# Adaptive-layernorm block with linear attention and a routed mixture of experts

A Trainium2 kernel in raw Bass, and a series of changes to it. Each change is traced through the code, then its result is given.

The kernel walks the tokens in units of two 128-token tiles, and `pipeline` runs each engine's step as Python prologue units, a `Fori` loop of two units a trip, and epilogue units. The first phase normalises `x_sb`, transposes it through PSUM, modulates it, splits it into high and low float32r halves, forms q, k and v, and sums the key-value products. The second phase applies attention from `q_sb` through `bank[0]`, adds it to `x_sb`, normalises again, routes, and runs eight gated experts. Semaphores order the engines: in the steps a producer increments once or a few times per unit, and nearly every wait there names a count derived from the unit by `u.count`. Several buffers have two uses; the last 16 tiles of `q_sb`, for example, hold the raw expert weights until `feature_map` writes q there.

## The inputs

The reference program's inputs, by name, type and shape:

~~~text
L0_attn_x: float32 [2, 2048, 256]
L0_attn_Wq: float32 [256, 256]
L0_attn_bq: float32 [256]
L0_attn_Wk: float32 [256, 256]
L0_attn_bk: float32 [256]
L0_attn_Wv: float32 [256, 256]
L0_attn_bv: float32 [256]
L0_attn_Wo: float32 [256, 256]
L0_attn_bo: float32 [256]
L0_ffn_w1: float32 [8, 256, 128]
L0_ffn_b1: float32 [8, 128]
L0_ffn_w2: float32 [8, 128, 256]
L0_ffn_b2: float32 [8, 256]
L0_ffn_centroids: float32 [8, 256]
L0_ffn_w_route: float32 [8, 256]
L0_c: float32 [2, 256]
L0_wmod: float32 [256, 1536]
~~~

## The kernel

This version passes the check below. Parts that the changes do not touch are left out, as marked.

~~~python
import concourse.bass as bass
from concourse import mybir
from contextlib import ExitStack
F32 = mybir.dt.float32
F32R = mybir.dt.float32r
ALU = mybir.AluOpType
ACT = mybir.ActivationFunctionType
AXX = mybir.AxisListType.X
P = 128
LN_EPS = 1e-5
DEN_EPS = 1e-6
NORM_EPS2 = 1e-24
GATE_MIN = 0.25
class Unit:
    def __init__(self, it, h, n_units, per_batch):
        self.it, self.h, self.n_units, self.per_batch = it, h, n_units, per_batch
    def plus(self, d):
        k = self.h + d
        return Unit(self.it + k // 2 if k // 2 else self.it, k % 2, self.n_units, self.per_batch)
    def __bool__(self):
        return not isinstance(self.it, int) or 0 <= 2 * self.it + self.h < self.n_units
    def count(self, n=1, c=0):
        return self.it * (2 * n) + (self.h * n + c)
    def tile(self, t):
        return self.it * 4 + (2 * self.h + t)
    def batch(self):
        return self.it // (self.per_batch // 2)
def wait(eng, sem, value):
    if isinstance(value, int) and value <= 0:
        return
    eng.wait_ge(sem, value)
N_SMALL = 9
def adaln_block(nc, x, wqkvT, bqk, bvT, woT, bo, w1, b1T, w2, b2, routeT, cT, wmod, out):
    S, E = x.shape
    B = cT.shape[1]
    NE, _, HID = w1.shape
    NC = E // P
    NT = S // P
    NU = NT // 2
    UPB = NU // B
    D = 16
    NH = E // D
    assert NC == 2 and HID == P and NE == 8 and UPB % 2 == 0
    NP = NE // 2
    ctx = ExitStack()
    with ctx:
        def sb(name, shape, dt=F32):
            return ctx.enter_context(nc.sbuf_tensor(name, shape, dt))
        def sem(name):
            return ctx.enter_context(nc.semaphore(name))
        def unit(u):
            return Unit(u // 2, u % 2, NU, UPB)
        def pipeline(eng, step, start, loop_from, loop_to):
            for u in range(start, loop_from):
                step(unit(u))
            with eng.Fori(loop_from // 2, loop_to // 2) as it:
                for h in range(2):
                    step(Unit(it, h, NU, UPB))
            for u in range(loop_to, NU):
                step(unit(u))
        x_sb = sb("x_sb", [P, NT, E])
        q_sb = sb("q_sb", [P, NT, E])
        ident = sb("ident", [P, P])
        ones_f = sb("ones_f", [P, P])
        ones_r = sb("ones_r", [P, P], F32R)
        head_mask = sb("head_mask", [P, P])
        sel = sb("sel", [P, NE, P], F32R)
        minus_half = sb("minus_half", [P, NE])
        c_sb = sb("c_sb", [P, NC, B])
        c_exp = sb("c_exp", [P, NC, B])
        c_den = sb("c_den", [P, NC, B])
        c_rec = sb("c_rec", [P, NC, B])
        c_silu = sb("c_silu", [P, NC, B])
        c_rep = sb("c_rep", [P, NC, B, P])
        early = sb("early", [P, NC * 6 * E])
        wmod_sb = early[:, :].rearrange("p (c n) -> p c n", c=NC)
        prod = early[:, 0:2 * E].rearrange("p (t e) -> p t e", t=2)
        mod_col = sb("mod_col", [P, 4, B])
        mod_row = sb("mod_row", [P, B, 4, E])
        gate_sign, gate_abs, gate_size = (q_sb[:, 10 + i, :] for i in range(3))
        wm_raw = sb("wm_raw", [P, NC * 3 * E])
        wm_hi = sb("wm_hi", [P, NC * 3 * E], F32R)
        wm_lo = sb("wm_lo", [P, NC * 3 * E], F32R)
        wqkv_raw, wqkv_hi, wqkv_lo = (m[:, :].rearrange("p (c n) -> p c n", c=NC) for m in (wm_raw, wm_hi, wm_lo))
        m_f, m_hi, m_lo = (m[:, 0:B * NC * E].rearrange("p (b c n) -> p b c n", b=B, c=NC)
                           for m in (wm_raw, wm_hi, wm_lo))
        qz_hi, qz_lo = (m[:, B * NC * E:].rearrange("p (c n) -> p c n", c=NC) for m in (wm_hi, wm_lo))
        early_q = q_sb[:, 0:10, :].rearrange("p t e -> p (t e)")
        bqk_raw = early_q[0:33, 0:2 * E]
        bqk_t = early_q[0:33, 2 * E:4 * E].bitcast(F32R)
        bo_raw = early_q[0:33, 4 * E:5 * E]
        bo_g = early_q[0:33, 5 * E:7 * E].rearrange("p (b e) -> p b e", b=B)
        bo_t = early_q[0:33, 7 * E:9 * E].bitcast(F32R).rearrange("p (b e) -> p b e", b=B)
        b2_raw = early_q[0:2 * NE, 9 * E:10 * E]
        bqk_r = sb("bqk_r", [P, 2 * E], F32R)
        bv_sb = sb("bv_sb", [P, NC])
        wo_sb = sb("wo_sb", [P, NC, E])
        bo_r = sb("bo_r", [P, B, E], F32R)
        w_raw = q_sb[:, NT - 2 * NE:NT, :]
        w1_raw = w_raw[:, 0:NE, :].rearrange("p (c g) (k j) -> p c (g k) j", c=NC, k=E // HID)
        w2_raw = w_raw[:, NE:2 * NE, :]
        w_hi = sb("w_hi", [P, 2 * NE, E], F32R)
        w_lo = sb("w_lo", [P, 2 * NE, E], F32R)
        w1_hi, w1_lo = (m[:, 0:NE, :].rearrange("p (c g) (k j) -> p c (g k) j", c=NC, k=E // HID) for m in (w_hi, w_lo))
        w2_hi, w2_lo = (m[:, NE:2 * NE, :] for m in (w_hi, w_lo))
        b1_sb = sb("b1_sb", [P, NE])
        b2_hi = sb("b2_hi", [P, E], F32R)
        b2_lo = sb("b2_lo", [P, E], F32R)
        route_raw = sb("route_raw", [P, NC, 2 * NE])
        route_hi = sb("route_hi", [P, NC, 2 * NE], F32R)
        route_lo = sb("route_lo", [P, NC, 2 * NE], F32R)
        cent_sq = sb("cent_sq", [P, NC, NE])
        cent_n2 = sb("cent_n2", [P, NE])
        cent_rn = sb("cent_rn", [P, NE])
        stats = sb("stats", [P, 2, 2, 6])
        mv = sb("mv", [P, 2, 2, 2])
        var_eps = sb("var_eps", [P, 2, 2])
        neg_mean = sb("neg_mean", [P, 2, 2])
# ... lines 119 to 160 left out
        bank = [ctx.enter_context(nc.psum_tensor(f"bank{i}", [P, 512], F32)) for i in range(8)]
# ... lines 162 to 183 left out
        o_prod = sem("o_prod"); o_den = sem("o_den"); o_z = sem("o_z"); o_qz = sem("o_qz"); o_tp = sem("o_tp")
        o_hi = sem("o_hi"); o_lo = sem("o_lo"); o_y = sem("o_y"); o_x1 = sem("o_x1")
        e_st = sem("e_st"); e_stats = sem("e_stats"); e_rstd = sem("e_rstd"); e_xc = sem("e_xc")
        e_h = sem("e_h"); e_sq = sem("e_sq"); e_n2 = sem("e_n2"); e_rn = sem("e_rn")
# ... lines 188 to 192 left out
        e_hhi = sem("e_hhi"); e_hlo = sem("e_hlo"); e_f2 = sem("e_f2"); e_yg = sem("e_yg"); e_y = sem("e_y"); e_gfs = sem("e_gfs")
        met_v = sem("met_v"); met_g = sem("met_g"); met_t = sem("met_t")
        def wait_alone(eng, met, on, value):
            wait(eng, on, value)
            if not isinstance(value, int):
                eng.sem_inc(met, 1)
        block = ctx.enter_context(nc.Block())
        @block.sync
        def _(sp):
            def load_x(it, h):
                t = it * 4 + 2 * h
                wait(sp, x_in[h], it * 16)
                sp.dma_start(x_sb[:, bass.ds(t, 2), :], x_tiles[:, bass.ds(t, 2), :]).then_inc(x_in[h], 16)
# ... lines 206 to 216 left out
            def store(u):
                wait(sp, e_y, u.count(1, 1))
                sp.dma_start(out_tiles[:, bass.ds(u.tile(0), 2), :],
                             x_sb[:, bass.ds(u.tile(0), 2), :]).then_inc(y_out[u.h], 16)
# ... lines 221 to 224 left out
        def _(pool):
# ... lines 226 to 246 left out
            def rstd_a(u):
                h = u.h
                wait(pool, a_stats, u.count(1, 1))
                wait(pool, a_xn, u.count(1, -1))
                gp.tensor_tensor(rstd[:, h, :], var_eps[:, h, :], minus_half[:, 0:2], ALU.pow).then_inc(a_pow, 1)
                wait(pool, a_pow, u.count(1, 1))
                gp.tensor_tensor(neg_mr[:, h, :], neg_mean[:, h, :], rstd[:, h, :], ALU.mult).then_inc(a_rstd, 1)
            def split_lo(u):
                h = u.h
                wait(pool, a_hi, u.count(1, 1))
                wait(pool, a_v, u.count(1, -1))
                gp.tensor_tensor(tr_lo[:, h, :, :], tr_f[:, h, :, :], tr_hi[:, h, :, :].bitcast(F32), ALU.subtract)\
                  .then_inc(a_lo, 1)
            def add_ksum(u):
                b = u.batch()
                for t in range(2):
                    wait(pool, a_fm, u.count(2, t + 1))
                    wait_alone(pool, met_g, a_kst, u.count(2, t + 1))
                    add = gp.tensor_tensor(k_sum[:, b, :], k_sum[:, b, :], k_sb[:, u.h, t, :], ALU.add)
                    add.then_inc(a_kst, 1)
            def step_a(u):
                if u.plus(1):
                    split_lo(u.plus(1))
                if u.plus(2):
                    rstd_a(u.plus(2))
                if u.plus(-1):
                    add_ksum(u.plus(-1))
            u0 = unit(0)
            rstd_a(u0)
            rstd_a(u0.plus(1))
            split_lo(u0)
            pipeline(gp, step_a, 0, 2, NU - 2)
            add_ksum(unit(NU - 1))
            pool.wait_ge(cent_n2_ready, 1)
            gp.tensor_tensor(cent_rn[:, :], cent_n2[:, :], minus_half[:, :], ALU.pow).then_inc(cent_ready, 1)
            def make_prod(u):
                if isinstance(u.it, int):
                    pool.wait_ge(f_ksrow, B)
                wait_alone(pool, met_g, o_z, u.count(1, 0))
                gp.tensor_tensor(prod[:, :, :], q_sb[:, bass.ds(u.tile(0), 2), :],
                                 ksum_row[:, bass.ds(u.batch(), 1), :].to_broadcast([P, 2, E]),
                                 ALU.mult).then_inc(o_prod, 1)
            def make_qz(u):
                wait(pool, o_z, u.count(1, 1))
                wait_alone(pool, met_g, o_tp, u.count(1, 0))
                q4 = q_sb[:, bass.ds(u.tile(0), 2), :].rearrange("p t (h d) -> p (t h) d", d=D)
                n4 = qz[:, :, :].rearrange("p t (h d) -> p (t h) d", d=D)
                z4 = z[:, :, :].rearrange("p t (h o) -> p (t h) o", o=1).to_broadcast([P, 2 * NH, D])
                gp.tensor_tensor(n4, q4, z4, ALU.mult).then_inc(o_qz, 1)
            def rstd_e(u):
                wait(pool, e_stats, u.count(1, 1))
                wait(pool, e_h, u.count(1, -1))
                gp.tensor_tensor(rstd[:, u.h, :], var_eps[:, u.h, :], minus_half[:, 0:2], ALU.pow)\
                  .then_inc(e_rstd, 1)
            def norm_e(u):
                wait(pool, e_n2, u.count(1, 1))
                wait(pool, e_gnat, u.count(1, -1))
                gp.tensor_tensor(h_rn[:, u.h, :], h_n2c[:, u.h, :], minus_half[:, 0:2], ALU.pow)\
                  .then_inc(e_rn, 1)
            def lo_e(u, p):
                s = p % 2
                wait(pool, e_hhi, u.count(NP, p + 1))
                wait(pool, e_f2, u.count(NP, p - 1))
                gp.tensor_tensor(hid_lo[:, s, :, :], hid_g[:, s, :, :], hid_hi[:, s, :, :].bitcast(F32),
                                 ALU.subtract).then_inc(e_hlo, 1)
            def add_experts(u):
                wait_alone(pool, met_g, e_yg, u.count(1, 1))
                xt = x_sb[:, bass.ds(u.tile(0), 2), :]
                gp.tensor_tensor(xt, xt, y_g[:, :, :], ALU.add).then_inc(e_y, 1)
            def step_e(u):
                if u.plus(4):
                    make_prod(u.plus(4))
                if u:
                    lo_e(u, 0)
                if u.plus(-1):
                    add_experts(u.plus(-1))
                if u.plus(1):
                    norm_e(u.plus(1))
                if u:
                    lo_e(u, 1)
                if u.plus(4):
                    make_qz(u.plus(4))
                if u:
                    lo_e(u, 2)
                if u.plus(3):
                    rstd_e(u.plus(3))
                if u:
                    lo_e(u, 3)
            pipeline(gp, step_e, -4, 2, NU - 4)
            add_experts(unit(NU - 1))
        @block.scalar
        def _(act):
            ac = nc.scalar
            act.dma_start(c_sb[:, :, :], cT.rearrange("(c p) b -> p c b", p=P)).then_inc(d_c, 16)
            act.dma_start(wmod_sb[:, :, :], wmod.rearrange("(c p) n -> p c n", p=P)).then_inc(d_wmod, 16)
            small = [(bqk_raw[0:1, :], bqk), (bqk_raw[32:33, :], bqk), (bo_raw[0:1, :], bo), (bo_raw[32:33, :], bo),
                     (bv_sb[:, :], bvT), (b1_sb[:, :], b1T), (b2_raw[0:NE, :], b2), (b2_raw[NE:2 * NE, :], b2),
                     (route_raw[:, :, :], routeT.rearrange("(c p) n -> p c n", p=P))]
            assert len(small) == N_SMALL
            for to, of in small:
                act.dma_start(to, of).then_inc(d_small, 16)
            act.dma_start(wo_sb[:, :, :], woT.rearrange("(c p) n -> p c n", p=P)).then_inc(d_wo, 16)
            act.wait_ge(d_c, 16)
            ac.activation(c_exp[:, :, :], c_sb[:, :, :], ACT.Exp, scale=-1.0).then_inc(c_exp_ready, 1)
            def normalise(u):
                wait(act, a_rstd, u.count(1, 1))
                wait(act, a_tp, u.count(1, -1))
                for t in range(2):
                    last = ac.activation(nat[:, u.h, t, :], x_sb[:, u.tile(t), :], ACT.Identity,
                                         bias=neg_mr[:, u.h, t:t + 1], scale=rstd[:, u.h, t:t + 1])
                last.then_inc(a_xn, 1)
            def modulate(u, b):
                wait(act, a_tp, u.count(1, 1))
                wait(act, a_lo, u.count(1, -1))
                tp = bank[u.h][:, :].rearrange(chunks, c=NC)
                for c in range(NC):
                    last = ac.activation(tr_f[:, u.h, c, :], tp[:, c, :], ACT.Identity,
                                         bias=mod_col[:, c, b:b + 1] if isinstance(b, int) else mod_col[:, c, bass.ds(b, 1)],
                                         scale=mod_col[:, 2 + c, b:b + 1] if isinstance(b, int) else mod_col[:, 2 + c, bass.ds(b, 1)])
                last.then_inc(a_hf, 1)
            def negative_part(u, t):
                wait(act, a_qk, u.count(2, t + 1))
                ac.activation(e_sb[:, t, :], bank[2 + t][:, :], ACT.Relu, scale=-1.0).then_inc(a_neg, 1)
            def exp_qk(u, t):
                wait(act, a_neg, u.count(2, t + 1))
                ac.activation(e_sb[:, t, :], e_sb[:, t, :], ACT.Exp, scale=-1.0).then_inc(a_exp, 1)
            def keep_v(u):
                wait(act, a_v, u.count(1, 1))
                wait(act, a_kv, u.count(1, -1))
                ac.activation(v_sb[:, u.h, :, :].rearrange("p t e -> p (t e)"), bank[4 + u.h][:, :], ACT.Copy)\
                  .then_inc(a_vs, 1)
            def step_a(u):
                if u.plus(1):
                    modulate(u.plus(1), u.plus(1).batch())
                negative_part(u, 0)
                if u.plus(2):
                    normalise(u.plus(2))
                exp_qk(u, 0)
                negative_part(u, 1)
                exp_qk(u, 1)
                keep_v(u)
            u0 = unit(0)
            normalise(u0)
            act.wait_ge(modcol_ready, 1)
            modulate(u0, 0)
            normalise(u0.plus(1))
            pipeline(ac, step_a, 0, 2, NU - 2)
            def hi_o(u):
                wait(act, o_tp, u.count(1, 1))
                wait(act, o_y, u.count(1, 0))
                ac.activation(qz_hi.rearrange("p c n -> p (c n)"), bank[0][:, :], ACT.Copy).then_inc(o_hi, 1)
            def square(u):
                wait(act, e_h, u.count(1, 1))
                wait(act, e_n2, u.count(1, -1))
                for t in range(2):
                    wait(act, e_sq, u.count(2, t))
                    ac.activation(sq[:, :], nat[:, u.h, t, :], ACT.Square,
                                  accum_out=h_n2[:, u.h, t:t + 1]).then_inc(e_sq, 1)
            def hi_e(u):
                wait(act, e_tp, u.count(1, 1))
                wait(act, e_f1, u.count(NP, -NP))
                ac.activation(tr_hi[:, u.h, :, :].rearrange("p c n -> p (c n)"), bank[0][:, :], ACT.Copy)\
                  .then_inc(e_hi, 1)
            def keep_logits(u):
                wait(act, e_route, u.count(1, 1))
                ac.activation(lg_t[:, :], bank[1][0:2 * NE, 0:2 * P], ACT.Copy).then_inc(e_lgs, 1)
            def exp_gates(u):
                wait(act, e_shift, u.count(1, 1))
                ac.activation(g_exp[:, :, :], shifted[:, :, :], ACT.Exp).then_inc(e_gexp, 1)
            def gelu(u, p):
                s = p % 2
                wait(act, e_f1, u.count(NP, p + 1))
                wait(act, e_mul, u.count(NP, p - 1))
                for j in range(2):
                    e = 2 * p + j
                    last = ac.activation(hid[:, s, j, :], bank[2 + s][:, 2 * P * j:2 * P * (j + 1)], ACT.Gelu,
                                         bias=b1_sb[:, e:e + 1])
                last.then_inc(e_gelu, 1)
            def hi_hid(u, p):
                s = p % 2
                wait(act, e_mul, u.count(NP, p + 1))
                wait(act, e_f2, u.count(NP, p - 1))
                ac.activation(hid_hi[:, s, :, :].rearrange("p j n -> p (j n)"),
                              hid_g[:, s, :, :].rearrange("p j n -> p (j n)"), ACT.Copy).then_inc(e_hhi, 1)
# ... lines 431 to 454 left out
        def _(pe):
            te = nc.tensor
            def mm3(out_ap, l_hi, l_lo, r_hi, r_lo, start, stop):
                te.matmul(out_ap, l_hi, r_hi, start=start, stop=False)
                te.matmul(out_ap, l_hi, r_lo, start=False, stop=False)
                return te.matmul(out_ap, l_lo, r_hi, start=False, stop=stop)
            def transposes(of, to):
                dst = to[:, :].rearrange(chunks, c=NC)
                for c in range(NC):
                    for t in range(2):
                        last = te.transpose(dst[:, c, t * P:(t + 1) * P], of[:, t, c * P:(c + 1) * P],
                                            ident[:, :])
                return last
# ... lines 468 to 481 left out
            def tp_a(u):
                wait(pe, a_xn, u.count(1, 1))
                wait(pe, a_hf, u.count(1, -1))
                transposes(nat[:, u.h, :, :], bank[u.h]).then_inc(a_tp, 1)
# ... lines 486 to 496 left out
                wait(pe, a_vs, u.count(1, -1))
                for t in range(2):
                    tok = slice(t * P, (t + 1) * P)
                    for c in range(NC):
                        last = mm3(bank[4 + h][:, t * E:(t + 1) * E], tr_hi[:, h, c, tok], tr_lo[:, h, c, tok],
                                   wqkv_hi[:, c, 2 * E:3 * E], wqkv_lo[:, c, 2 * E:3 * E], c == 0, c == NC - 1)
                last.then_inc(a_v, 1)
            def kv(u):
                h = u.h
                wait(pe, a_fm, u.count(2, 2))
                wait(pe, a_vs, u.count(1, 1))
                wait(pe, a_acc, u.count(1, -1))
                for c in range(NC):
                    f = slice(c * P, (c + 1) * P)
                    for t in range(2):
                        last = te.matmul(bank[6 + h][:, f], v_sb[:, h, t, f], k_sb[:, h, t, f],
                                         start=(t == 0), stop=(t == 1))
                last.then_inc(a_kv, 1)
            def step_a(u):
                if u.plus(1):
                    tp_a(u.plus(1))
                qkv(u)
                if u.plus(-1):
                    kv(u.plus(-1))
            u0 = unit(0)
            pe.wait_ge(const_ready, 1)
            tp_a(u0)
            pe.wait_ge(qkv_ready, 1)
            pe.wait_ge(small_ready, 1)
            pe.wait_ge(modrow_step, 8 * B)
            pipeline(te, step_a, 0, 2, NU - 2)
            kv(unit(NU - 1))
            pe.wait_ge(a_acc, NU)
            for c in range(NC):
                last = te.matmul(bank[6][:, 0:NE], ones_f[:, :], cent_sq[:, c, :], start=(c == 0), stop=(c == NC - 1))
            last.then_inc(cent_done, 1)
            pe.wait_ge(a_kst, 2 * NU + 1)
            for b in range(B):
                last = te.matmul(bank[7][:, b * E:(b + 1) * E], ones_f[:, :], k_sum[:, b, :], start=True, stop=True)
            last.then_inc(f_ksum, 1)
            pe.wait_ge(d_wo, 16)
            for b in range(B):
                pe.wait_ge(f_kvm, b + 1)
                for c in range(NC):
                    last = te.matmul(bank[4 + b][:, c * E:(c + 1) * E], kv_m[:, b, c, :], wo_sb[:, c, :],
                                     start=True, stop=True)
                last.then_inc(f_m, 1)
            def tp_o(u):
                wait(pe, o_qz, u.count(1, 1))
                wait(pe, o_x1, u.count(1, 0))
                wait(pe, e_lo, u.count(1, -1))
                transposes(qz[:, :, :], bank[0]).then_inc(o_tp, 1)
            def attend(u):
                b = u.batch()
                wait(pe, o_lo, u.count(1, 1))
                for t in range(2):
                    tok = slice(t * P, (t + 1) * P)
                    to = bank[0][:, t * E:(t + 1) * E]
                    te.matmul(to, ones_r[:, :], bo_r[:, b, :], start=True, stop=False)
                    for c in range(NC):
                        last = mm3(to, qz_hi[:, c, tok], qz_lo[:, c, tok], m_hi[:, b, c, :], m_lo[:, b, c, :],
                                   False, c == NC - 1)
                last.then_inc(o_y, 1)
            pe.wait_ge(f_ready, B)
            def tp_e(u):
                wait(pe, e_h, u.count(1, 1))
                if u.plus(1):
                    wait(pe, o_x1, u.count(1, 2))
                transposes(nat[:, u.h, :, :], bank[0]).then_inc(e_tp, 1)
            def route(u):
                h = u.h
                wait(pe, e_lo, u.count(1, 1))
                wait(pe, e_gT, u.count(1, 0))
                for c in range(NC):
                    last = mm3(bank[1][0:2 * NE, 0:2 * P], route_hi[:, c, :], route_lo[:, c, :],
                               tr_hi[:, h, c, :], tr_lo[:, h, c, :], c == 0, c == NC - 1)
                last.then_inc(e_route, 1)
            def tp_logits(u):
                wait_alone(pe, met_t, e_lgs, u.count(1, 1))
                for t in range(2):
                    last = te.transpose(bank[1][:, t * 2 * NE:(t + 1) * 2 * NE], lg_t[:, t * P:(t + 1) * P],
                                        ident[0:2 * NE, 0:2 * NE])
                last.then_inc(e_lgT, 1)
            def tp_gates(u):
                wait(pe, e_gnat, u.count(1, 1))
                for t in range(2):
                    last = te.transpose(bank[1][0:2 * NE, t * P:(t + 1) * P], g_hilo[:, t, :], ident[:, :])
                last.then_inc(e_gTp, 1)
            def first(u, p):
                h, s = u.h, p % 2
                wait(pe, e_gelu, u.count(NP, p - 1))
                for j in range(2):
                    e = 2 * p + j
                    to = bank[2 + s][:, 2 * P * j:2 * P * (j + 1)]
                    for c in range(NC):
                        last = mm3(to, w1_hi[:, c, e, :], w1_lo[:, c, e, :], tr_hi[:, h, c, :], tr_lo[:, h, c, :],
                                   c == 0, c == NC - 1)
                last.then_inc(e_f1, 1)
            def spread_gates(u, p):
                s = p % 2
                if p == 0:
                    wait(pe, e_gT, u.count(1, 1))
                wait(pe, e_mul, u.count(NP, p - 1))
                for j in range(2):
                    last = te.matmul(bank[4 + s][:, 2 * P * j:2 * P * (j + 1)], sel[:, 2 * p + j, :], gT[:, u.h, :],
                                     start=True, stop=True)
                last.then_inc(e_gb, 1)
# ... lines 604 to 655 left out
        def _(dve):
            ve = nc.vector
            TT = ve.tensor_tensor
# ... lines 659 to 674 left out
            def stats_of(u, x_ready, st, done, pooled):
                h = u.h
                x_ready()
                for t in range(2):
                    last = ve.bn_stats(stats[:, h, t, :], x_sb[:, u.tile(t), :])
                last.then_inc(st, 1)
                wait(dve, pooled, u.count(1, -1))
                wait_alone(dve, met_v, st, u.count(2, 1))
                for t in range(2):
                    last = ve.bn_aggr(mv[:, h, t, :], stats[:, h, t, :])
                last.then_inc(st, 1)
                wait(dve, st, u.count(2, 2))
                ve.tensor_scalar(neg_mean[:, h, :], mv[:, h, :, 0], -1.0, None, ALU.mult)
                ve.tensor_scalar(var_eps[:, h, :], mv[:, h, :, 1], LN_EPS, None, ALU.add).then_inc(done, 1)
            def stats_a(u):
                stats_of(u, lambda: dve.wait_ge(x_in[u.h], (u.it + 1) * 16), a_st, a_stats, a_rstd)
            u0 = unit(0)
            stats_a(u0)
            stats_a(u0.plus(1))
            dve.wait_ge(d_qkv, 16)
            for c in range(NC):
# ... lines 696 to 727 left out
            for row in (0, 32):
                for b in range(B):
                    last = TT(bo_g[row:row + 1, b, :], bo_raw[row:row + 1, :], mod_row[row:row + 1, b, 0, :], ALU.mult)
            last.then_inc(small_step, 1)
            dve.wait_ge(small_step, 1)
            ve.tensor_copy(bo_t[32:33, :, :], bo_g[32:33, :, :])
            ve.tensor_copy(b2_hi[0:2 * NE, :], b2_raw[:, :])
            ve.tensor_copy(route_hi[:, :, :], route_raw[:, :, :]).then_inc(small_step, 1)
            dve.wait_ge(small_step, 2)
            ve.tensor_copy(bqk_r[0:1, :], bqk_raw[0:1, :])
            TT(bqk_r[32:33, :], bqk_raw[32:33, :], bqk_t[32:33, :].bitcast(F32), ALU.subtract)
            ve.tensor_copy(bo_r[0:1, :, :], bo_g[0:1, :, :])
            TT(bo_r[32:33, :, :], bo_g[32:33, :, :], bo_t[32:33, :, :].bitcast(F32), ALU.subtract)
            TT(b2_lo[0:2 * NE, :], b2_raw[:, :], b2_hi[0:2 * NE, :].bitcast(F32), ALU.subtract)
            TT(route_lo[:, :, :], route_raw[:, :, :], route_hi[:, :, :].bitcast(F32), ALU.subtract)
            dve.wait_ge(const_ready, 1)
            ve.tensor_copy(sel[:, :, :], sel_f[:, :, :])
            TT(cent_sq[:, :, :], route_raw[:, :, 0:NE], route_raw[:, :, 0:NE], ALU.mult).then_inc(small_ready, 1)
            def split_a(u):
                h = u.h
                wait(dve, a_hf, u.count(1, 1))
                wait(dve, a_v, u.count(1, -1))
                ve.tensor_copy(tr_hi[:, h, :, :], tr_f[:, h, :, :]).then_inc(a_hi, 1)
            def feature_map(u, t):
                h = u.h
                wait(dve, a_exp, u.count(2, t + 1))
                if t == 0:
                    wait(dve, a_kv, u.count(1, -1))
                    wait(dve, a_kst, u.count(2, -1))
                ve.scalar_tensor_tensor(q_sb[:, u.tile(t), :], bank[2 + t][:, 0:E], 1.0, e_sb[:, t, 0:E],
                                        ALU.add, ALU.max)
                ve.scalar_tensor_tensor(k_sb[:, h, t, :], bank[2 + t][:, E:2 * E], 1.0, e_sb[:, t, E:2 * E],
                                        ALU.add, ALU.max).then_inc(a_fm, 1)
            def add_kv(u):
                b = u.batch()
                wait(dve, a_kv, u.count(1, 1))
                wait(dve, a_acc, u.count(1, 0))
                acc = kv_acc[:, b, :, :].rearrange("p c n -> p (c n)")
                TT(acc, acc, bank[6 + u.h][:, 0:E], ALU.add).then_inc(a_acc, 1)
            def split_weights(u):
                i = u.count(1, 0)
                if isinstance(i, int):
                    dve.wait_ge(d_w, 48)
                src = w_raw[:, bass.ds(i, 1), :]
                hi = w_hi[:, bass.ds(i, 1), :]
                ve.tensor_copy(hi, src).then_inc(w_hi_done, 1)
                wait(dve, w_hi_done, u.count(1, 1))
                TT(w_lo[:, bass.ds(i, 1), :], src, hi.bitcast(F32), ALU.subtract).then_inc(w_ready, 1)
            def step_a(u):
                if u.plus(1):
                    split_weights(u.plus(1))
                if u.plus(1):
                    split_a(u.plus(1))
                if u.plus(2):
                    stats_a(u.plus(2))
                feature_map(u, 0)
                feature_map(u, 1)
                if u.plus(-1):
                    add_kv(u.plus(-1))
            dve.wait_ge(acc_zero, 1)
            split_a(u0)
            split_weights(u0)
            pipeline(ve, step_a, 0, 2, NU - 2)
            add_kv(unit(NU - 1))
            dve.wait_ge(cent_done, 1)
            ve.tensor_scalar(cent_n2[:, :], bank[6][:, 0:NE], NORM_EPS2, None, ALU.max).then_inc(cent_n2_ready, 1)
            dve.wait_ge(f_ksum, 1)
            for b in range(B):
                ve.tensor_copy(ksum_row[:, b, :], bank[7][:, b * E:(b + 1) * E]).then_inc(f_ksrow, 1)
            dve.wait_ge(f_ksrow, B)
            dve.wait_ge(a_acc, NU)
            for b in range(B):
                if b:
                    dve.wait_ge(f_kvm, b)
                for c in range(NC):
                    last = ve.scalar_tensor_tensor(kv_b[:, c, :], ksum_row[:, b, c * P:(c + 1) * P],
                                                   bv_sb[:, c:c + 1], kv_acc[:, b, c, :], ALU.mult, ALU.add)
                last.then_inc(f_step, 1)
                dve.wait_ge(f_step, 3 * b + 1)
                for c in range(NC):
                    last = TT(kv_m[:, b, c, :], kv_b[:, c, :], head_mask[:, :], ALU.mult)
                last.then_inc(f_kvm, 1)
                dve.wait_ge(f_m, b + 1)
                for c in range(NC):
                    last = TT(m_f[:, b, c, :], bank[4 + b][:, c * E:(c + 1) * E], mod_row[:, b, 0, :], ALU.mult)
                last.then_inc(f_step, 1)
                dve.wait_ge(f_step, 3 * b + 2)
                ve.tensor_copy(m_hi[:, b, :, :], m_f[:, b, :, :]).then_inc(f_step, 1)
                dve.wait_ge(f_step, 3 * b + 3)
                TT(m_lo[:, b, :, :], m_f[:, b, :, :], m_hi[:, b, :, :].bitcast(F32), ALU.subtract)\
                    .then_inc(f_ready, 1)
            def denominators(u):
                wait(dve, o_prod, u.count(1, 1))
                wait(dve, o_qz, u.count(1, 0))
                ve.tensor_reduce(den[:, :, :].rearrange("p t h -> p (t h)"),
                                 prod[:, :, :].rearrange("p t (h d) -> p (t h) d", d=D),
                                 axis=AXX, op=ALU.add).then_inc(o_den, 1)
                wait(dve, o_den, u.count(2, 1))
                ve.tensor_scalar(den_e[:, :, :], den[:, :, :], DEN_EPS, None, ALU.add).then_inc(o_den, 1)
                wait(dve, o_den, u.count(2, 2))
                ve.reciprocal(z[:, :, :], den_e[:, :, :]).then_inc(o_z, 1)
            def lo_o(u):
                wait(dve, o_hi, u.count(1, 1))
                TT(qz_lo.rearrange("p c n -> p (c n)"), bank[0][:, :],
                   qz_hi.rearrange("p c n -> p (c n)").bitcast(F32), ALU.subtract).then_inc(o_lo, 1)
            def add_attention(u):
                wait(dve, o_y, u.count(1, 1))
                xt = x_sb[:, bass.ds(u.tile(0), 2), :]
                TT(xt, xt, bank[0][:, :].rearrange("p (t e) -> p t e", t=2), ALU.add).then_inc(o_x1, 1)
            def stats_e(u):
                def x_ready():
                    wait_alone(dve, met_v, o_x1, u.count(1, 1))
                stats_of(u, x_ready, e_st, e_stats, e_rstd)
            def modulate_e(u):
                h, b = u.h, u.batch()
                wait(dve, e_rstd, u.count(1, 1))
                wait(dve, e_tp, u.count(1, -1))
                wait(dve, e_sq, u.count(2, -2))
                for t in range(2):
                    ve.scalar_tensor_tensor(xc[:, t, :], x_sb[:, u.tile(t), :], mv[:, h, t, 0:1],
                                            mod_row[:, b, 2, :], ALU.subtract, ALU.mult).then_inc(e_xc, 1)
                for t in range(2):
                    wait(dve, e_xc, u.count(2, t + 1))
                    last = ve.scalar_tensor_tensor(nat[:, h, t, :], xc[:, t, :], rstd[:, h, t:t + 1],
                                                   mod_row[:, b, 1, :], ALU.mult, ALU.add)
                last.then_inc(e_h, 1)
            def clip_norm(u):
                wait(dve, e_sq, u.count(2, 2))
                wait(dve, e_rn, u.count(1, -1))
                ve.tensor_scalar(h_n2c[:, u.h, :], h_n2[:, u.h, :], NORM_EPS2, None, ALU.max).then_inc(e_n2, 1)
            def lo_e(u):
                h = u.h
                wait(dve, e_hi, u.count(1, 1))
                TT(tr_lo[:, h, :, :].rearrange("p c n -> p (c n)"), bank[0][:, :],
                   tr_hi[:, h, :, :].rearrange("p c n -> p (c n)").bitcast(F32), ALU.subtract).then_inc(e_lo, 1)
            def gate(u, p):
                s = p % 2
                wait(dve, e_gelu, u.count(NP, p + 1))
                wait(dve, e_gb, u.count(NP, p + 1))
                wait(dve, e_hlo, u.count(NP, p - 1))
                TT(hid_g[:, s, :, :].rearrange("p j n -> p (j n)"), hid[:, s, :, :].rearrange("p j n -> p (j n)"),
                   bank[4 + s][:, :], ALU.mult).then_inc(e_mul, 1)
            G = 8
            def gates_a(u):
                wait(dve, e_lgT, u.count(1, 1))
                wait(dve, e_rn, u.count(1, 1))
                lg = bank[1][:, 0:4 * NE].rearrange("p (t k) -> p t k", t=2)
                TT(cosw[:, :, :], lg[:, :, 0:NE],
                   cent_rn[:, :].rearrange("p (o e) -> p o e", o=1).to_broadcast([P, 2, NE]), ALU.mult)\
                    .then_inc(e_gstep, 1)
                wait(dve, e_gstep, u.count(G, 1))
                for t in range(2):
                    last = ve.scalar_tensor_tensor(logit[:, t, :], cosw[:, t, :], h_rn[:, u.h, t:t + 1],
                                                   lg[:, t, NE:2 * NE], ALU.mult, ALU.add)
                last.then_inc(e_gstep, 1)
                wait_alone(dve, met_v, e_gstep, u.count(G, 2))
                for t in range(2):
                    last = ve.max(top[:, t, :], logit[:, t, :])
                last.then_inc(e_gstep, 1)
                wait(dve, e_gstep, u.count(G, 3))
                TT(shifted[:, :, :], logit[:, :, :], top[:, :, 0:1].to_broadcast([P, 2, NE]), ALU.subtract)\
# ... lines 889 to 910 left out
            def keep_gates(u):
                wait(dve, e_gTp, u.count(1, 1))
                wait(dve, e_gb, u.count(NP, -NP))
                ve.tensor_copy(gT[0:2 * NE, u.h, :], bank[1][0:2 * NE, 0:2 * P]).then_inc(e_gT, 1)
            def scale_experts(u):
                b = u.batch()
                wait(dve, e_f2, u.count(NP, NP))
                wait(dve, e_y, u.count(1, 0))
                for t in range(2):
                    last = TT(y_g[:, t, :], bank[6 + t][:, 0:E], mod_row[:, b, 3, :], ALU.mult)
                last.then_inc(e_yg, 1)
# ... lines 922 to 955 left out
def kernel(**inputs):
    import numpy as np
    import concourse.bacc as bacc
    from concourse.bass_utils import run_bass_kernel_spmd
    a = {k.replace("L0_", ""): np.asarray(v) for k, v in inputs.items()}
    B, S, E = a["attn_x"].shape
# ... lines 962 to 978 left out
    for name, value in given.items():
        value = np.ascontiguousarray(value)
        arrays[f"in_{name}"] = value
        args.append(nc.dram_tensor(f"in_{name}", value.shape, mybir.dt.from_np(value.dtype), kind="ExternalInput").ap())
    out = nc.dram_tensor("out_0", (B * S, E), F32, kind="ExternalOutput").ap()
# ... lines 984 to 987 left out
~~~

## The check

Each version is built for the chip and then run in the instruction-level simulator with its race detector on. The run must end, and the outputs must be finite and agree with the reference within bounds. A version can fail by a data race (a PSUM bank conflict among them), a semaphore race, a deadlock, NaN or inf, wrong values, a read of memory that it has not written, or a refusal by the build. The simulator fills memory that was never written with NaN and refuses most reads of bytes that still belong to an earlier tile.

## Change 1, to the kernel above

~~~diff
--- before.py
+++ after.py
@@ -326,6 +326,8 @@
                     lo_e(u, 1)
                 if u.plus(4):
                     make_qz(u.plus(4))
+                if u.plus(1):
+                    norm_e(u.plus(1))
                 if u:
                     lo_e(u, 2)
                 if u.plus(3):
~~~

The change adds a second call of `norm_e(u.plus(1))` to the Pool's `step_e`, between `make_qz(u.plus(4))` and `lo_e(u, 2)`. Two things are to be checked: whether the counts of `e_rn` that `gates_a` and `clip_norm` wait for still stand for the units they name, and whether every write of `h_rn` and read of `h_n2c` by `norm_e` is ordered against the Vector engine's accesses.

Every `norm_e` call ends in `.then_inc(e_rn, 1)`, so `e_rn` now rises by two per unit. `gates_a` waits for `u.count(1, 1)`, which is u + 1, and `clip_norm` for u - 1. At u = -1 `step_e` calls `norm_e` twice for unit 0, which leaves `e_rn` at 2. `gates_a` of unit 1 waits for exactly 2, so its wait needs neither `norm_e` call of unit 1.

`h_n2c` stays ordered: `clip_norm` of unit u waits for `e_sq`, which goes back through `e_h` and `e_rstd` to `rstd_e` of unit u. The Pool issues that behind both `norm_e` calls of unit u - 2, and by the Trainium skill's GPSIMD Engine Reference each core finishes its share of one instruction before the next.

`h_rn` has no such chain. The `e_lgT` wait in `gates_a` goes back through `e_lgs` and `e_route` to the router matmul. The `scalar_tensor_tensor` that fills `logit` therefore reads `h_rn[:, u.h, t:t + 1]` at u.h = 1 unordered against the Pool's `ALU.pow` into that slot, which is a data race.

Verdict: it fails with a data race.

Result: the version failed with a data race.

~~~text
RaceCondition: Single-core race (core 0)
READ(h_rn) without proper synchronization with prior op WRITE(h_rn) which is Pool instruction #113, but this READ is only synchronized with Pool instructions through #109.
Prior Instruction I-343 :  PL TensorTensor wait:S[e_n2]>=2 out=[dt.float32@h_rn_set+2:[[4, 128], [1, 2]]] in=[dt.float32@h_n2c_set+2:[[4, 128], [1, 2]], dt.float32@minus_half_set:[[8, 128], [1, 2]]] op=AluOpType.pow  update:S[e_rn]++1
[cut]
~~~

## Change 2, to the kernel above

~~~diff
--- before.py
+++ after.py
@@ -836,7 +836,7 @@
                 TT(xt, xt, bank[0][:, :].rearrange("p (t e) -> p t e", t=2), ALU.add).then_inc(o_x1, 1)
             def stats_e(u):
                 def x_ready():
-                    wait_alone(dve, met_v, o_x1, u.count(1, 1))
+                    wait(dve, o_x1, u.count(1, 1))
                 stats_of(u, x_ready, e_st, e_stats, e_rstd)
             def modulate_e(u):
                 h, b = u.h, u.batch()
~~~

The change replaces `wait_alone` by a plain `wait` on `o_x1` in `x_ready` of `stats_e`, so that `met_v` is no longer incremented there. Two things are to be checked: whether `bn_stats` in `stats_of` still reads `x_sb` only after `add_attention` has written that unit, and whether no wait in the kernel depends on the increment of `met_v` that goes away.

`add_attention` writes unit u's two tiles of `x_sb` and ends in `.then_inc(o_x1, 1)`, one increment per unit. `tp_o` of unit u waits for u of them, so the increment that makes u + 1 is unit u's own, and `x_ready` waits for `u.count(1, 1)`, u + 1. `wait_alone` began with the same call, `wait(eng, on, value)`, so semaphore and value are unchanged. The semaphore, which the Trainium skill's VectorE page gives as one cure for a stale same-engine read after write, is still there. `bn_stats` now directly follows a wait on a loop value, the form that `stats_a` has in `dve.wait_ge(x_in[u.h], (u.it + 1) * 16)`.

`wait_alone` tests `on` and hands `met` only to `eng.sem_inc(met, 1)`, after the test, and only where the value is no Python int. Prologue and epilogue units add nothing, so `met_v` does not count finished units. `stats_of` and `gates_a` raise it too, from the same queue, while the waits in `stats_of` name `pooled` and `st`. No wait in the kernel names `met_v`, so no consumer loses its order.

Verdict: it passes the check.

Result: the version passed the check.

## Change 3, on top of change 2

~~~diff
--- before.py
+++ after.py
@@ -320,12 +320,12 @@
                     lo_e(u, 0)
                 if u.plus(-1):
                     add_experts(u.plus(-1))
-                if u.plus(1):
-                    norm_e(u.plus(1))
                 if u:
                     lo_e(u, 1)
                 if u.plus(4):
                     make_qz(u.plus(4))
+                if u.plus(1):
+                    norm_e(u.plus(1))
                 if u:
                     lo_e(u, 2)
                 if u.plus(3):
@@ -774,8 +774,7 @@
                 wait(dve, w_hi_done, u.count(1, 1))
                 TT(w_lo[:, bass.ds(i, 1), :], src, hi.bitcast(F32), ALU.subtract).then_inc(w_ready, 1)
             def step_a(u):
-                if u.plus(1):
-                    split_weights(u.plus(1))
+                split_weights(u)
                 if u.plus(1):
                     split_a(u.plus(1))
                 if u.plus(2):
@@ -786,7 +785,6 @@
                     add_kv(u.plus(-1))
             dve.wait_ge(acc_zero, 1)
             split_a(u0)
-            split_weights(u0)
             pipeline(ve, step_a, 0, 2, NU - 2)
             add_kv(unit(NU - 1))
             dve.wait_ge(cent_done, 1)
~~~

The change moves the Pool's `norm_e(u.plus(1))` behind `make_qz(u.plus(4))`, and has the Vector engine's `step_a` call `split_weights(u)` instead of splitting one unit ahead. Two things are to be checked: whether `lo_e(u, 1)` and `make_qz(u.plus(4))` can finish without the `e_rn` increment now behind them, and whether `split_weights` reads each `w_raw` tile before `feature_map` overwrites it in `q_sb`.

`make_qz(u.plus(4))` waits for `o_z` at u + 5, which `denominators` raises on the Vector queue; `lo_e(u, 1)` waits for `e_hhi` at 4u + 2. The moved increment is one that `gates_a` needs on that same Vector queue, so it now stands behind waits on Vector's work, a hazard of its own. The Pool enters `step_e` only after `add_ksum(unit(NU - 1))`, which waits for `a_fm` at 2 * NU, so every `feature_map` comes first.

`w_raw` is the last 2 * NE = 16 tiles of `q_sb`, one per unit, so NU = 16, NT = 32, and unit u reads tile 16 + u. `feature_map` of unit u writes tiles 2u and 2u + 1. At u = 15 both touch tile 31 in one step. The `TT` into `w_lo` reads it and raises `w_ready`; the `w_hi_done` wait covers only the `tensor_copy`, and `feature_map` waits for `a_exp`, `a_kv` and `a_kst`.

The write of `q_sb` is thus unordered against that read, a data race.

Verdict: it fails with a data race.

Result: the version failed with a data race.

~~~text
RaceCondition: Single-core race (core 0)
WRITE(q_sb) without proper synchronization with prior op READ(q_sb) which is DVE instruction #272, but this WRITE is only synchronized with DVE instructions through #271.
Prior Instruction I-3371 : DVE TensorTensor wait:S[w_hi_done]>=16 out=[dt.float32r@w_lo_set+3840:[[4096, 128], [1, 256]]] in=[dt.float32@q_sb_set+7936:[[8192, 128], [1, 256]], dt.float32@w_hi_set+3840:[[4096, 128], [1, 256]]] op=AluOpType.subtract  update:S[w_ready]++1
[cut]
~~~
